# A change to a kernel

A Trainium2 kernel in raw Bass. Each change is traced through the code before it is run; then its result is given, and at the end why.

## The inputs

From the reference program:

~~~python
kernel_name = 'mk_seq_postln_d1_jaxref_r4_c8ba6e'
~~~

The reference program's inputs, by name, type and shape:

~~~text
L0_attn_x: float32 [4, 1024, 512]
L0_attn_Wk: float32 [512, 512]
L0_attn_bk: float32 [512]
L0_attn_Wv: float32 [512, 512]
L0_attn_bv: float32 [512]
L0_attn_Wr: float32 [512, 512]
L0_attn_br: float32 [512]
L0_attn_Wo: float32 [512, 512]
L0_attn_bo: float32 [512]
L0_attn_tmk: float32 [1, 1, 512]
L0_attn_tmv: float32 [1, 1, 512]
L0_attn_tmr: float32 [1, 1, 512]
L0_attn_time_decay: float32 [512]
L0_attn_time_first: float32 [512]
L0_ffn_wg: float32 [512, 8]
L0_ffn_W: float32 [8, 512, 512]
L0_ffn_b: float32 [8, 512]
~~~

## The kernel

This version passes the check below. Parts that the changes do not touch are left out, as marked.

~~~python
from contextlib import ExitStack
import concourse.bass as bass
from concourse import mybir
ALU = mybir.AluOpType
ACT = mybir.ActivationFunctionType
AX_X = mybir.AxisListType.X
F32 = mybir.dt.float32
F32R = mybir.dt.float32r
I32 = mybir.dt.int32
U32 = mybir.dt.uint32
P = 128
BATCH, TIME, H = 4, 1024, 512
EXPERTS = 8
CH = H // P
TB = 512
HALVES = TIME // TB
BLOCKS = BATCH * HALVES
PAIRS = CH // 2
CHUNKS = BLOCKS * CH
TPB = TB // P
TOKENS = BATCH * TIME
# ... lines 22 to 26 left out
MIXED = TILES - FULL + EXPERTS - 1
SORTED = FULL + MIXED
COLS = FULL + LEFT + (FULL + LEFT) % 2
STEPS = TILES - FULL
RING = 6
PART = 8
BIAS_RING = 3
# ... lines 34 to 41 left out
HI, LO = range(2)
SQ, SA, SB = range(3)
VEC_BK, VEC_BV, VEC_BR, VEC_MK, VEC_MV, VEC_MR, VEC_DECAY, VEC_FIRST = range(8)
def wait(eng, sem, value):
    if not isinstance(value, int) or value > 0:
        eng.wait_ge(sem, value)
class Block:
    def __init__(self, i, batch, half, prev=True, prev2=True):
        self.i, self.batch, self.half = i, batch, half
        self.prev, self.prev2 = prev, prev2
def walk(eng, step, block_loop):
    step(Block(0, 0, 0, prev=False, prev2=False))
    step(Block(1, 0, 1, prev2=False))
    with block_loop(1, BATCH - 1) as b:
        step(Block(b * 2, b, 0))
# ... lines 57 to 62 stand in the diff
        def place(name, shape, dtype, at=None):
            size = 4
            for n in shape[1:]:
                size *= n
            size = (size + 31) // 32 * 32
            offset = cursor[0] if at is None else at
            if at is None:
                cursor[0] += size
            return nc.alloc_sbuf_tensor_at(name, shape, dtype, offset=offset)
# ... lines 72 to 76 left out
        w_kvr = [place(f"w_kvr{m}", [P, 2, CH, H], F32R, at=part_at["w", m]) for m in (K, V, R)]
        mixed = [place(f"mixed{m}", [P, 2, CH, TB], F32R, at=part_at["x", m]) for m in (K, V, R)]
        unsplit = [place(f"unsplit{m}", [P, 2, CH, TB], F32, at=part_at["x", m]) for m in (K, V, R)]
        w_e_raw = place("w_e_raw", [P, EXPERTS, CH, H], F32, at=base)
# ... lines 81 to 84 left out
        pad_at = xb_at + 4 * CH * (TB + 1)
        assert pad_at + 3 * 4 * H <= xb_at + mat and pad_at % 32 == 16
        w_e_hi = place("w_e_hi", [P, EXPERTS, CH, H], F32R, at=base + 4 * mat)
        rw_at = base + 6 * mat
        rw = place("rw", [P, HALVES, CH, TB], F32, at=rw_at)
        cursor[0] = base + 8 * mat
        w_o_at = cursor[0]
        w_o = place("w_o", [P, CH, H], F32)
        diff_at = cursor[0]
        diff = place("diff", [P, CH, TB], F32)
        temps_at = cursor[0]
        ee = place("ee", [P, 2, 2, TB], F32)
        evn = place("evn", [P, 2, 2, TB], F32)
        er = place("er", [P, 2, 2, TB], F32)
        e2 = place("e2", [P, 2, TB], F32)
        ev2 = place("ev2", [P, TB], F32)
        state = place("state", [P, 2, 3, TB + 1], F32)
        cursor[0] = max(cursor[0], temps_at + 4 * 11 * 1024)
        rows_at = cursor[0]
# ... lines 104 to 110 stand in the diff
        wdec = place("wdec", [P, CH], F32)
        uw = place("uw", [P, CH], F32)
        nbr = place("nbr", [P, CH], F32)
# ... lines 114 to 121 stand in the diff
        mean = place("mean", [P, 2 * TPB], F32)
        eps_t = place("eps_t", [P, 1], F32)
# ... lines 124 to 126 left out
        ones = place("ones", [P, P], F32R)
# ... lines 128 to 152 left out
        nmr2 = place("nmr2", [P, RING], F32)
        assert cursor[0] <= nc.sbuf_usable_end, cursor[0]
# ... lines 155 to 162 stand in the diff
        e2_at = temps_at + 6 * pair
        state_at = e2_at + pair + 4 * TB
        place_early = [place(f"place_early{n}", [P, PART, P], F32R, at=at) for n, at in enumerate((ee_at, evn_at, er_at))]
        xg = place("xg", [P, RING, ROW], F32, at=temps_at)
        xgT_at = temps_at + 4 * RING * ROW
        xgT = [place(f"xgT{n}", [P, 2, CH, P], F32R, at=xgT_at + n * 2 * 4 * CH * P) for n in range(3)]
        x1T_last = place("x1T_last", [P, 2, CH, P], F32, at=state_at - 2 * 4 * H)
        assert xgT_at + 3 * 2 * 4 * CH * P <= state_at - 2 * 4 * H
        rows_last = place("rows_last", [P, TPB, H], F32, at=state_at)
        yo_at = [state_at + (TPB + n) * 4 * H for n in range(3)] + [rows_at + n * 4 * H for n in range(3)]
        yo = [place(f"yo{n}", [P, H], F32, at=at) for n, at in enumerate(yo_at)]
        assert yo_at[2] + 4 * H <= rows_at
        squares = place("squares", [P, H], F32, at=x1T_at)
# ... lines 176 to 194 left out
        bias = place("bias", [P, BIAS_RING, H], F32, at=cursor[0])
# ... lines 196 to 229 left out
        kb = ctx.enter_context(nc.psum_tensor("kb", [P, TB], F32))
        eb = ctx.enter_context(nc.psum_tensor("eb", [P, TB], F32))
        vb = ctx.enter_context(nc.psum_tensor("vb", [P, TB], F32))
        rb = ctx.enter_context(nc.psum_tensor("rb", [P, TB], F32))
        y_ps = ctx.enter_context(nc.psum_tensor("y_ps", [P, 2, H], F32))
        t_ps = ctx.enter_context(nc.psum_tensor("t_ps", [P, CH, P], F32))
        lists_ps = ctx.enter_context(nc.psum_tensor("lists_ps", [P, H], F32))
        lg_ps = lists_ps[:, 0:TILES * EXPERTS].rearrange("p (t e) -> p t e", e=EXPERTS)
        last_banks = [rb[:], vb[:], y_ps[:, 0, :], y_ps[:, 1, :]]
        late_ps = eb[:, 0:LATE * EXPERTS].rearrange("p (t e) -> p t e", e=EXPERTS)
        turned_ps = [kb[:].rearrange("p (c q) -> p c q", c=CH), t_ps[:]]
        def sem(name):
            return ctx.enter_context(nc.semaphore(name))
# ... lines 243 to 253 stand in the diff
        q_in, ab_in, carried = sem("q_in"), sem("ab_in"), sem("carried")
        q_scanned, d_ready = sem("q_scanned"), sem("d_ready")
# ... lines 256 to 260 left out
        r_capped, den_ready = sem("r_capped"), sem("den_ready")
        den_ln, recip_guess, guess_tried, newton = sem("den_ln"), sem("recip_guess"), sem("guess_tried"), sem("newton")
# ... lines 263 to 269 stand in the diff
        route_const, routed, hot_ready, shifted = sem("route_const"), sem("routed"), sem("hot_ready"), sem("shifted")
        gate_exp, gate_ready, gate_stored = sem("gate_exp"), sem("gate_ready"), [sem(f"gate_stored{n}") for n in range(2)]
        counted, slot_placed, tile_placed, listed = sem("counted"), sem("slot_placed"), sem("tile_placed"), sem("listed")
        ids_ready, tiles_ready, last_loaded, last_stored = (
            sem("ids_ready"), sem("tiles_ready"), sem("last_loaded"), sem("last_stored"))
        we_loaded, we_hi = [sem(f"we_loaded{e}") for e in range(EXPERTS)], sem("we_hi")
        we_split = sem("we_split")
        row_means, row_squared = sem("row_means"), sem("row_squared")
# ... lines 278 to 283 left out
        def wait_apart(eng, sem, value):
            if not isinstance(value, int) or value > 0:
                eng.wait_ge(sem, value)
                if not isinstance(value, int):
                    eng.sem_inc(waits_passed, 1)
        def home(e):
# ... lines 290 to 296 stand in the diff
        we_v = w_experts.rearrange("e (c p) o -> e p c o", p=P)
        out_v = out.rearrange("b t h -> (b t) h")
        @block.sync
        def _(sp):
            def load_x(n, batch, half):
                if half == 0:
# ... lines 303 to 314 stand in the diff
                    sp.dma_start(x1_v[n * TPB + j], rows[:, j]).then_inc(row_stored[j], 16)
            def load_experts(experts):
                for e in experts:
                    sp.dma_start(w_e_raw[:, home(e)], we_v[e]).then_inc(we_loaded[e], 16)
            def step(s):
# ... lines 320 to 328 stand in the diff
                if s.prev:
                    store_rows(m, (0, 1))
            sp.dma_start(vec[:], vectors).then_inc(vec_loaded, 16)
            for hp in range(2):
                half = slice(2 * hp, 2 * hp + 2)
                sp.dma_start(xb[:, half, 1:], xT_v[0, :, half, 0:TB]).then_inc(x_first[hp], 16)
# ... lines 335 to 355 stand in the diff
            sp.wait_ge(k_filled, CHUNKS)
            load_experts((2, 3))
            sp.wait_ge(v_filled, CHUNKS)
            load_experts((4, 5))
# ... lines 360 to 367 stand in the diff
                sp.wait_ge(x1_ready, last * TPB + (j + 1))
                sp.dma_start(x1_v[last * TPB + j], rows_last[:, j]).then_inc(last_stored, 16)
            def load_bias(tile_expert, k, n):
                e = sp.value_load(tile_expert[0:1, bass.ds(k, 1)], min_val=0, max_val=EXPERTS - 1)
                sp.dma_start(bias[:, n], b_experts[bass.ds(e, 1), :].rearrange("u o -> (u o)").partition_broadcast(P)).then_inc(bias_loaded[n], 16)
# ... lines 373 to 397 left out
        def _(pe):
            def project(i, m, c):
                g = i * CH + c
                if m == K:
                    bank, filled = kb[:], k_filled
                    wait(pe, d_ready, g)
                elif m == V:
                    bank, filled = vb[:], v_filled
                    wait(pe, evn_ready, g)
                else:
                    bank, filled = rb[:], r_filled
                    wait(pe, den_ready, g)
# ... lines 410 to 412 left out
                if first and m != K:
                    pe.wait_ge(w_lo, m + 2)
                o = c * P
                k = 0
                for h in range(CH):
                    if first and m == K and h % 2 == 0:
                        pe.wait_ge(w_lo, h // 2 + 1)
                        pe.wait_ge(mixed_lo, h // 2 + 1)
                    for a, bb in ((HI, HI), (HI, LO), (LO, HI)):
                        mm = pe.matmul(bank, w_kvr[m][:, a, h, o:o + P], mixed[m][:, bb, h, :],
# ... lines 423 to 441 stand in the diff
                for c in range(CH):
                    mm = pe.transpose(bank[:, c, :], rows[:, j, c * P:(c + 1) * P], ident[:])
                mm.then_inc(row_turned, 1)
            def logits(n, j, bank):
                if isinstance(n, int) and n == 0 and j == 0:
                    pe.wait_ge(wg_loaded, 16)
                pe.wait_ge(x1T_moved, n * TPB + (j + 1))
                for c in range(CH):
                    mm = pe.matmul(bank, x1T[:, c, :], wgs[:, c, :], start=(c == 0), stop=(c == CH - 1))
                mm.then_inc(logits_done, 1)
            def step(s):
                i, m, m2 = s.i, s.i - 1, s.i - 2
                project(i, V, 1)
                if s.prev2:
                    turn_rows(m2, 0)
                project(i, R, 0)
                if s.prev2:
# ... lines 459 to 493 left out
            before, earlier = last - 1, last - 2
            def count(hot, n, turn):
# ... lines 496 to 498 left out
                pe.matmul(lists_ps[:, n:2 * n], ones[:], hot_all, start=True, stop=True).then_inc(counted, 1)
# ... lines 500 to 516 left out
            project_out(before, 0, 0)
            project(last, R, 3)
            for j in range(1, TPB):
                project_out(before, 0, j)
            def out_last(j):
                bank = last_banks[j]
                pe.wait_ge(wkv_done, last * 2 + 2)
                if j == 0:
                    pe.wait_ge(den_ready, CHUNKS)
                elif j == 1:
# ... lines 527 to 535 stand in the diff
                if j >= 2:
                    pe.wait_ge(x1T_moved, last * TPB + (j - 1))
                for c in range(CH):
                    mm = pe.transpose(last_banks[j % 2][:, c * P:(c + 1) * P], rows_last[:, j, c * P:(c + 1) * P], ident[:])
                mm.then_inc(row_turned, 1)
            def logits_last(j):
                pe.wait_ge(x1T_moved, last * TPB + (j + 1))
                for c in range(CH):
                    mm = pe.matmul(late_ps[:, TPB + j, :], x1T_last[:, j % 2, c, :], wgs[:, c, :], start=(c == 0), stop=(c == CH - 1))
                mm.then_inc(logits_done, 1)
            def list_full():
                for t in range(EARLY):
# ... lines 548 to 550 left out
                    mm = pe.matmul(lists_ps[:, 0:COLS], place_early[t // PART][:, t % PART, :], place_k[:, t, :],
                                   start=(t == 0), stop=(t == EARLY - 1))
                mm.then_inc(listed, 1)
            def list_mixed():
                pe.wait_ge(slot_placed, EARLY // PART + 1)
                pe.wait_ge(tile_placed, 2)
                for t in range(LATE):
                    mm = pe.matmul(lists_ps[:, 0:MIXED], place_late[:, t, :], place_k2[:, t, :],
                                   start=(t == 0), stop=(t == LATE - 1))
                mm.then_inc(listed, 1)
            def turn(k, r, n):
                pe.wait_ge(gathered[n], r * 16 + 16)
                wait(pe, turned_lo, k - 1)
                parity = n % 2
                for c in range(CH):
                    mm = pe.transpose(turned_ps[parity][:, c, :], xg[:, n, c * P:(c + 1) * P], ident[:])
                mm.then_inc(turned, 1)
            def place_of(numbers, k):
                return pe.value_load(numbers[0:1, bass.ds(k, 1)], min_val=0, max_val=EXPERTS - 1)
            def expert(k, n, p, following=()):
# ... lines 571 to 573 left out
                for c in range(CH):
                    for a, w in ((HI, w_e_hi), (HI, w_e_lo), (LO, w_e_hi)):
                        mm = pe.matmul(y_ps[:, n % 2, :], xgT[n % 3][:, a, c, :],
# ... lines 577 to 636 left out
        def _(act):
# ... lines 638 to 653 left out
            def decay(i, c):
# ... lines 655 to 657 left out
                act.activation(eb[:], state[:, c % 2, SQ, 0:TB], ACT.Relu, scale=-1.0).then_inc(e1_arg, 1)
                act.wait_ge(e1_arg, g + 1)
                act.activation(eb[:], eb[:], ACT.Exp, scale=-1.0).then_inc(e1_ready, 1)
            def keep(i, c):
# ... lines 662 to 664 left out
                act.activation(carry[:, c, :], state[:, c % 2, :, TB], ACT.Copy).then_inc(carried, 1)
            def enter_q(c, half, batch):
                src = start_state[:, c, SQ:SQ + 1]
                if half == 1:
                    act.wait_ge(carried, batch * CH + (c + 1))
                    src = carry[:, c, SQ:SQ + 1]
                act.activation(state[:, c % 2, SQ, 0:1], src, ACT.Copy).then_inc(q_in, 1)
            def enter_ab(i, c, half, batch):
                wait(act, num_added, i * CH + (c - 1))
                src = start_state[:, c, SA:SB + 1]
                if half == 1:
                    act.wait_ge(carried, batch * CH + (c + 1))
                    src = carry[:, c, SA:SB + 1]
                act.activation(state[:, c % 2, SA:SB + 1, 0], src, ACT.Copy).then_inc(ab_in, 1)
            def weight_arg(i, c):
# ... lines 680 to 682 left out
                act.activation(ee[:, p, b, :], state[:, b, SQ, 0:TB], ACT.Relu, bias=cap_u[:, c:c + 1]).then_inc(e_arg, 1)
            def weight_now(i, c):
                g = i * CH + c
                act.wait_ge(e_arg, g + 1)
                act.activation(ee[:, c // 2, c % 2, :], ee[:, c // 2, c % 2, :], ACT.Exp, bias=cap27[:], scale=-1.0).then_inc(e_ready, 1)
            def reciprocal_guess(i, p):
                g = i * 2 + p
                act.wait_ge(den_ready, i * CH + (2 * p + 2))
                act.activation(er[:, p], ee[:, p], ACT.Ln, scale=2.0 ** -LN_SHIFT).then_inc(den_ln, 1)
                act.wait_ge(den_ln, g + 1)
                act.activation(er[:, p], er[:, p], ACT.Exp, bias=cap_t[:], scale=-1.0).then_inc(recip_guess, 1)
# ... lines 694 to 700 stand in the diff
                act.wait_ge(nmr_ready, n * 2 + (h + 1))
                for j in range(2 * h, 2 * h + 2):
                    act.activation(rows[:, j], rows[:, j], ACT.Identity, bias=nmr[:, j:j + 1],
                                   scale=rstd[:, j:j + 1]).then_inc(x1_ready, 1)
            def move_turned(n, j, bank=t_ps):
                act.wait_ge(row_turned, n * TPB + (j + 1))
                act.activation(x1T[:], bank[:], ACT.Copy).then_inc(x1T_moved, 1)
# ... lines 708 to 710 left out
            def step(s):
                i, m, m2 = s.i, s.i - 1, s.i - 2
                after = (1 - s.half, s.batch + s.half)
                here = (s.half, s.batch)
                if s.prev:
                    reciprocal_guess(m, 1)
                if s.prev2:
# ... lines 718 to 759 left out
                if s.half == 0:
# ... lines 761 to 774 left out
            for hp in range(2):
                act.wait_ge(w_k_loaded[hp], 16)
# ... lines 777 to 784 stand in the diff
            mix_hi(0, V, 1)
            act.wait_ge(w_loaded[R], 16)
            act.activation(w_kvr[R][:, HI], w_raw[R][:], ACT.Copy).then_inc(w_hi, 1)
# ... lines 788 to 798 left out
            last = BLOCKS - 1
            before, earlier = last - 1, last - 2
            here = (1, BATCH - 1)
            def expert_hi(e):
                act.wait_ge(we_loaded[e], 16)
                act.activation(w_e_hi[:, home(e)], w_e_raw[:, home(e)], ACT.Copy).then_inc(we_hi, 1)
# ... lines 805 to 807 left out
            def squares_of(source, q):
                wait(act, row_squared, q)
                act.activation(ev2[:], source, ACT.Square, bias=mean[:, q:q + 1],
# ... lines 811 to 817 stand in the diff
                act.activation(rstd[:, two], rstd[:, two], ACT.Ln, bias=eps_t[:], scale=1.0 / H).then_inc(var_ln, 1)
                act.wait_ge(var_ln, before * 2 + (h + 1))
                act.activation(rstd[:, two], rstd[:, two], ACT.Exp, scale=-0.5).then_inc(rstd_ready, 1)
                act.wait_ge(rstd_ready, before * 2 + (h + 1))
                act.activation(nmr[:, 2 * h:2 * h + 1], mean[:, 2 * h:2 * h + 1], ACT.Copy, scale=rstd[:, 2 * h:2 * h + 1])
# ... lines 823 to 829 stand in the diff
                act.wait_ge(var_ln, last * 2 + (j + 1))
                act.activation(rstd[:, j:j + 1], rstd[:, j:j + 1], ACT.Exp, scale=-0.5).then_inc(rstd_ready, 1)
                act.wait_ge(rstd_ready, last * 2 + (j + 1))
                act.activation(nmr[:, j:j + 1], mean[:, TPB + j:TPB + j + 1], ACT.Copy, scale=rstd[:, j:j + 1]).then_inc(nmr_ready, 1)
            def norm_last(j):
                act.wait_ge(nmr_ready, last * 2 + (j + 1))
                act.activation(rows_last[:, j], rows_last[:, j], ACT.Identity, bias=nmr[:, j:j + 1],
                               scale=rstd[:, j:j + 1]).then_inc(x1_ready, 1)
            def move_last(j):
                act.wait_ge(row_turned, last * TPB + (j + 1))
                act.activation(x1T_last[:, j % 2], last_banks[j % 2].rearrange("p (c q) -> p c q", c=CH), ACT.Copy).then_inc(x1T_moved, 1)
            reciprocal_guess(before, 1)
# ... lines 842 to 895 left out
            def norm2(k, n):
# ... lines 897 to 903 left out
                act.activation(yo[n][:], yo[n][:], ACT.Identity, bias=nmr2[:, n:n + 1],
                               scale=rstd2[:, n:n + 1]).then_inc(out_ready, 1)
            move_gathered(0, 0)
            move_gathered(1, 1)
            act.wait_ge(y_filled, TILES)
# ... lines 909 to 935 left out
        def _(pool):
            def mix_lo(n, m, hp):
                pool.wait_ge(mixed_hi, n * 6 + (2 * m + hp + 1))
# ... lines 939 to 944 stand in the diff
                pool.wait_ge(b_scanned, g + 1)
                pool.wait_ge(evn_ready, g + 1)
                pool.tensor_tensor(ee[:, p, b, :], ee[:, p, b, :], state[:, b, SB, 0:TB], ALU.add).then_inc(den_added, 1)
                pool.wait_ge(a_scanned, g + 1)
                pool.tensor_tensor(evn[:, p, b, :], evn[:, p, b, :], state[:, b, SA, 0:TB], ALU.add).then_inc(num_added, 1)
            def step(s):
# ... lines 951 to 956 left out
                mix_lo(i + 1, K, 1)
# ... lines 958 to 963 stand in the diff
            pool.affine_select(out=ident[:], in_=ident[:], compare_op=ALU.not_equal, fill=1.0, base=0,
                               pattern=[[-1, P]], channel_multiplier=1).then_inc(ident_ready, 1)
# ... lines 966 to 977 left out
            rc[-1].then_inc(ident_zero, 1)
            pool.wait_ge(ident_zero, 2)
# ... lines 980 to 982 left out
            pool.affine_select(out=behind[:], in_=filled[:], compare_op=ALU.is_gt, fill=-1.0, base=0,
                               pattern=[[1, P]], channel_multiplier=-1).then_inc(ident_zero, 1)
            pool.wait_ge(ident_zero, 3)
            pool.memset(filled[:], 1.0).then_inc(ident_zero, 1)
            pool.wait_ge(ident_zero, 4)
            pool.tensor_copy(ones[:], filled[:]).then_inc(route_const, 1)
            for hp in range(2):
                pool.wait_ge(w_hi, hp + 1)
                half = slice(2 * hp, 2 * hp + 2)
                pool.tensor_tensor(w_kvr[K][:, LO, half], w_raw[K][:, half], w_kvr[K][:, HI, half].bitcast(F32), ALU.subtract).then_inc(w_lo, 1)
# ... lines 993 to 998 stand in the diff
            mix_lo(last, R, 1)
            for c in range(CH):
                leave(last, c)
            def gather(k):
                if k >= RING:
                    pool.wait_ge(y_taken, TILES + k - RING + 3)
# ... lines 1005 to 1008 left out
            def scatter(k):
                pool.wait_ge(out_ready, k + 1)
                row_ids = ids_full[:, k, :] if k < FULL else ids_mixed[:, k - FULL, :]
                pool.indirect_dma_start(
                    out=out_v, out_offset=bass.IndirectOffsetOnAxis(ap=row_ids, axis=0),
                    in_=yo[k % RING][:], in_offset=None, bounds_check=TOKENS - 1, oob_is_err=False).then_inc(scattered[k % RING], 16)
            def late_rows():
                pool.wait_ge(ids_ready, 2)
                pool.wait_ge(zero_stored, 16)
# ... lines 1018 to 1036 left out
        def _(dve):
# ... lines 1038 to 1076 left out
            def scan_num(i, c):
                g = i * CH + c
                dve.wait_ge(ev2_ready, g + 1)
                dve.tensor_tensor_scan(state[:, c % 2, SA, 1:], eb[:], ev2[:],
                                       state[:, c % 2, SA, 0:1], ALU.mult, ALU.add).then_inc(a_scanned, 1)
            def weigh_now(i, c):
# ... lines 1083 to 1086 left out
                dve.scalar_tensor_tensor(out=evn[:, c // 2, c % 2, :], in0=vb[:], scalar=vec[:, VEC_BV, c:c + 1],
                                         in1=ee[:, c // 2, c % 2, :], op0=ALU.add, op1=ALU.mult).then_inc(evn_ready, 1)
# ... lines 1089 to 1092 left out
            def denominator(i, c):
# ... lines 1094 to 1096 left out
                dve.scalar_tensor_tensor(out=ee[:, c // 2, c % 2, :], in0=rb[:], scalar=1.0, in1=ee[:, c // 2, c % 2, :],
                                         op0=ALU.add, op1=ALU.mult).then_inc(den_ready, 1)
            def try_guess(i, p):
                g = i * 2 + p
                dve.wait_ge(recip_guess, g + 1)
                dve.tensor_tensor(ee[:, p], ee[:, p], er[:, p], ALU.mult).then_inc(guess_tried, 1)
            def refine(i, p):
                g = i * 2 + p
                dve.wait_ge(guess_tried, g + 1)
                dve.scalar_tensor_tensor(out=er[:, p], in0=ee[:, p], scalar=2.0, in1=er[:, p],
                                         op0=ALU.subtract, op1=ALU.mult).then_inc(newton, 1)
            def result(i, half, p):
                g = i * 2 + p
                dve.wait_ge(newton, g + 1)
                if not isinstance(i, int) or i > 1:
                    dve.wait_ge(y_filled, (i - 1) * TPB)
# ... lines 1113 to 1140 stand in the diff
                scan_den(i, c)
                scan_num(i, c)
            def step(s):
# ... lines 1144 to 1147 left out
                if s.prev2:
                    shift(m2, 1)
                if s.prev:
                    try_guess(m, 1)
                    refine(m, 1)
                    result(m, 1 - s.half, 1)
# ... lines 1154 to 1168 left out
                result(i, s.half, 0)
# ... lines 1170 to 1178 left out
                if s.prev:
                    shift(m, 0)
                    add_rows(m, 2)
                mix_matrix(i + 1, R, 0)
                mix_matrix(i + 1, R, 1)
                cap_gate(i, 3)
                if s.prev:
# ... lines 1186 to 1200 stand in the diff
            dve.tensor_scalar(nbr[:], vec[:, VEC_BR, :], -1.0, None, ALU.mult).then_inc(vec_ready, 1)
            dve.wait_ge(decay_exp, 1)
            dve.tensor_scalar(wdec[:], wdec[:], -1.0, None, ALU.mult).then_inc(vec_ready, 1)
# ... lines 1204 to 1206 left out
            dve.tensor_scalar(cap_u[:], uw[:], -1.0, EXPONENT_CAP, ALU.mult, ALU.add).then_inc(vec_ready, 1)
            dve.wait_ge(vec_ready, 4)
            dve.sem_inc(y_taken, 2)
            dve.memset(xb[:, :, 0:1], 0.0).then_inc(x_padded, 1)
            dve.wait_ge(x_padded, 1)
            for hp in range(2):
                half = slice(2 * hp, 2 * hp + 2)
                dve.wait_ge(x_first[hp], 16)
                dve.tensor_tensor(diff[:, half], xb[:, half, 1:], xb[:, half, 0:TB], ALU.subtract).then_inc(diffed, 1)
                dve.wait_ge(diffed, hp + 1)
                mix_matrix(0, K, hp)
            def first_lo(m, hp):
                dve.wait_ge(mixed_hi, 2 * m + hp + 1)
                dve.tensor_tensor(mixed[m][:, LO, 2 * hp:2 * hp + 2, :], unsplit[m][:, LO, 2 * hp:2 * hp + 2, :],
# ... lines 1221 to 1235 stand in the diff
            walk(dve, step, dve.Fori)
            last = BLOCKS - 1
            before, earlier = last - 1, last - 2
# ... lines 1239 to 1247 left out
            def largest(t, n, bank, out):
                dve.wait_ge(logits_done, t + n)
                link(dve.tensor_reduce(mx[:, t:t + n], bank, AX_X, ALU.max))
                dve.tensor_tensor(out[:], bank, over(mx[:, t:t + n, None], [P, n, EXPERTS]), ALU.subtract).then_inc(shifted, 1)
# ... lines 1252 to 1274 left out
            def place_tiles(part, t, n, columns):
# ... lines 1276 to 1278 left out
                dve.tensor_tensor(part[:], part[:].bitcast(F32), over(token1[:, t:t + n, None], shape), ALU.mult).then_inc(tile_placed, 1)
            def tile_experts(n, ends_of, edges, compared, expert_i, slot_i):
# ... lines 1281 to 1284 left out
                link(dve.tensor_scalar(moved_e[:, 0:n], tile_e[:, 0:n], 2.0, float(EXPERTS), ALU.is_lt, ALU.mult))
# ... lines 1286 to 1289 left out
            def add_last(j):
                dve.wait_ge(last_loaded, TPB * 16)
                dve.wait_ge(y_filled, last * TPB + (j + 1))
                q = TPB + j
                dve.scalar_tensor_tensor(out=rows_last[:, j], in0=rows_last[:, j], scalar=1.0, in1=last_banks[j],
# ... lines 1295 to 1309 stand in the diff
                dve.tensor_tensor(w_e_lo[:, p], w_e_raw[:, p], w_e_hi[:, p].bitcast(F32), ALU.subtract).then_inc(we_split, 1)
# ... lines 1311 to 1316 left out
            def early_ranks():
                dve.wait_ge(counted, 1)
                link(dve.tensor_tensor_scan(flat(work_early), flat(seg_early), early_counts[1], 0.0, ALU.mult, ALU.add))
# ... lines 1320 to 1353 left out
            dve.wait_ge(mixed_f32, BLOCKS * 6)
# ... lines 1355 to 1364 left out
            refine(last, 0)
            result(last, 1, 0)
# ... lines 1367 to 1387 stand in the diff
                place_slots(place_early[n], n * PART, PART)
# ... lines 1389 to 1391 left out
            link(dve.tensor_tensor(left_end[:], ranked[:, 1, :], taken[:], ALU.subtract))
            link(dve.tensor_tensor(n_left[:], counts[:, 0, 1:], n_taken[:], ALU.subtract))
# ... lines 1394 to 1551 left out
~~~

## The check

Each version is built for the chip and then run in the instruction-level simulator with its race detector on. The run must end, and the outputs must be finite and agree with the reference within bounds. A version can fail by a data race, a semaphore race, a deadlock, NaN or inf, wrong values, a read of memory that it has not written, or a refusal by the build. The simulator fills memory that was never written with NaN and refuses most reads of bytes that still belong to an earlier tile. The race detector takes semaphore waits and drains, with what follows from them, as order. Queue order serves between TensorE's matmuls and transposes, except in the row-tile case below; on another engine it does not order a compute instruction's write after an earlier compute instruction's read, whatever the distance. It also counts as data races, when nothing orders them, two engines on one PSUM bank and 32-partition quadrant, reads included; two matmuls from different row tiles of one tiling mode into one bank and quadrant; and two Pool instructions in which different Q7 cores both read or both write the same 16 partitions, the cores being counted from each operand's start partition. A wait on an engine's compute instruction covers its earlier compute instructions. Most reads of SBUF or PSUM bytes last written under another tensor's name are refused, padding included.

## Change 1, to the kernel above

~~~diff
--- before.py
+++ after.py
@@ -57,6 +57,7 @@
         step(Block(b * 2 + 1, b, 1))
     step(Block(BLOCKS - 2, BATCH - 1, 0))
 def build(nc, x, xT, w_square, w_experts, vectors, bo, b_experts, wg, out):
+    x_biased = nc.dram_tensor("x_biased", [TOKENS, H], F32, kind="Internal").ap()
     x1_rows = nc.dram_tensor("x1_rows", [TOKENS + 1, ROW], F32, kind="Internal").ap()
     with ExitStack() as ctx:
         cursor = [0]
@@ -104,7 +105,6 @@
         rows = place("rows", [P, TPB, H], F32)
         x1T_at = cursor[0]
         x1T = place("x1T", [P, CH, P], F32)
-        bo2 = place("bo2", [P, H], F32R)
         ident = place("ident", [P, P], F32)
         vec = place("vec", [P, 8, CH], F32)
         wgs = place("wgs", [P, CH, EXPERTS], F32)
@@ -114,8 +114,6 @@
         cap_u = place("cap_u", [P, CH], F32)
         start_state = place("start_state", [P, CH, 3], F32)
         carry = place("carry", [P, CH, 3], F32)
-        bn = place("bn", [P, TPB, 6], F32)
-        stats = place("stats", [P, TPB, 2], F32)
         rstd = place("rstd", [P, TPB], F32)
         nmr = place("nmr", [P, TPB], F32)
         row_sum = place("row_sum", [P, 2 * TPB], F32)
@@ -155,8 +153,6 @@
         filled = place("filled", [P, P], F32, at=x1T_at)
         w_raw = [place(f"w_raw{m}", [P, CH, H], F32, at=at)
                  for m, at in enumerate((temps_at, temps_at + 4 * 4 * TB, temps_at + 4 * 8 * TB))]
-        b_raw = place("b_raw", [1, H], F32, at=pad_at + 16)
-        b_split = place("b_split", [1, 2, H], F32R, at=pad_at + 16 + 4 * H)
         zero_row = place("zero_row", [1, ROW], F32, at=rw_at)
         pair = 4 * 2 * TB
         ee_at, evn_at, er_at = temps_at, temps_at + 2 * pair, temps_at + 4 * pair
@@ -243,11 +239,11 @@
         waits_passed = sem("waits_passed")
         vec_loaded, w_loaded = sem("vec_loaded"), {n: sem(f"w_loaded{n}") for n in (V, R, O)}
         x_first, w_k_loaded = [sem(f"x_first{n}") for n in range(2)], [sem(f"w_k_loaded{n}") for n in range(2)]
-        bias_zero = sem("bias_zero")
-        wg_loaded, bias_moved, zero_stored = sem("wg_loaded"), sem("bias_moved"), sem("zero_stored")
+        x_copied, x_summed = sem("x_copied"), sem("x_summed")
+        wg_loaded, zero_stored = sem("wg_loaded"), sem("zero_stored")
         consts_set, decay_exp, vec_ready = sem("consts_set"), sem("decay_exp"), sem("vec_ready")
-        w_hi, w_lo, b_hi, b_lo = sem("w_hi"), sem("w_lo"), sem("b_hi"), sem("b_lo")
-        ident_zero, ident_ready, bo_loaded = sem("ident_zero"), sem("ident_ready"), sem("bo_loaded")
+        w_hi, w_lo = sem("w_hi"), sem("w_lo")
+        ident_zero, ident_ready = sem("ident_zero"), sem("ident_ready")
         x_loaded, x_padded, diffed, mixed_f32 = sem("x_loaded"), sem("x_padded"), sem("diffed"), sem("mixed_f32")
         mixed_hi, mixed_lo = sem("mixed_hi"), sem("mixed_lo")
         k_filled, v_filled, r_filled = sem("k_filled"), sem("v_filled"), sem("r_filled")
@@ -263,7 +259,7 @@
         wkv_done = sem("wkv_done")
         row_loaded = [sem(f"row_loaded{j}") for j in range(TPB)]
         row_stored = [sem(f"row_stored{j}") for j in range(TPB)]
-        y_filled, y_taken, bn_done, stats_done = sem("y_filled"), sem("y_taken"), sem("bn_done"), sem("stats_done")
+        y_filled, y_taken, squares_done, stats_done = sem("y_filled"), sem("y_taken"), sem("squares_done"), sem("stats_done")
         row_turned, x1T_moved = sem("row_turned"), sem("x1T_moved")
         var_ln, rstd_ready, nmr_ready, x1_ready = sem("var_ln"), sem("rstd_ready"), sem("nmr_ready"), sem("x1_ready")
         logits_done = sem("logits_done")
@@ -290,7 +286,9 @@
             return (e + EXPERTS - 2) % EXPERTS
         block = ctx.enter_context(nc.Block())
         xT_v = xT.rearrange("b (c p) t -> b p c t", p=P)
-        x_v = x.rearrange("b (n p) h -> (b n) p h", p=P)
+        x_block = x.rearrange("b (n q) h -> (b n) q h", q=TB)
+        sum_block = x_biased.rearrange("(n q) h -> n q h", q=TB)
+        sum_v = x_biased.rearrange("(n p) h -> n p h", p=P)
         x1_v = x1_rows[0:TOKENS, 0:H].rearrange("(n p) h -> n p h", p=P)
         gate_v = x1_rows[0:TOKENS, H:].rearrange("(n p) u -> p n u", p=P)
         w_v = w_square.rearrange("m (c p) o -> m p c o", p=P)
@@ -303,12 +301,14 @@
                     sp.dma_start(xb[:, :, 1:], xT_v[batch, :, :, 0:TB]).then_inc(x_loaded, 16)
                 else:
                     sp.dma_start(xb[:], xT_v[batch, :, :, TB - 1:]).then_inc(x_loaded, 16)
+            def copy_block(n):
+                sp.dma_start(sum_block[n], x_block[n]).then_inc(x_copied, 16)
             def load_rows(n, tiles, first=False):
                 for j in tiles:
                     if not first:
                         wait_apart(sp, row_turned, n * TPB + (j + 1 - TPB))
                         wait_apart(sp, row_stored[j], n * 16)
-                    sp.dma_start(rows[:, j], x_v[n * TPB + j]).then_inc(row_loaded[j], 16)
+                    sp.dma_start(rows[:, j], sum_v[n * TPB + j]).then_inc(row_loaded[j], 16)
             def store_rows(n, tiles):
                 for j in tiles:
                     wait_apart(sp, x1_ready, n * TPB + (j + 1))
@@ -320,9 +320,12 @@
                 i, m = s.i, s.i - 1
                 wait_apart(sp, mixed_f32, i * 6 + 6)
                 load_x(i + 1, s.batch + s.half, 1 - s.half)
+                copy_block(i + 1)
                 if not s.prev:
+                    sp.wait_ge(x_summed, 16)
                     load_rows(0, range(TPB), first=True)
                 if s.prev2:
+                    wait_apart(sp, x_summed, m * 16 + 16)
                     load_rows(m, (0, 1))
                     store_rows(i - 2, (2, 3))
                     load_rows(m, (2, 3))
@@ -335,21 +338,18 @@
             for hp in range(2):
                 half = slice(2 * hp, 2 * hp + 2)
                 sp.dma_start(w_raw[K][:, half], w_v[K][:, half]).then_inc(w_k_loaded[hp], 16)
-            sp.dma_start(b_raw[:], bo).then_inc(bo_loaded, 16)
             for n in (V, R):
                 sp.dma_start(w_raw[n][:], w_v[n]).then_inc(w_loaded[n], 16)
             sp.dma_start(w_o[:], w_v[O]).then_inc(w_loaded[O], 16)
             sp.dma_start(wgs[:], wg.rearrange("(c p) e -> p c e", p=P)).then_inc(wg_loaded, 16)
             sp.wait_ge(consts_set, 1)
             sp.dma_start(x1_rows[TOKENS:TOKENS + 1, :], zero_row[:]).then_inc(zero_stored, 16)
-            sp.wait_ge(b_lo, 1)
-            sp.wait_ge(bias_zero, 1)
-            for s in range(2):
-                sp.dma_start(bo2[s:s + 1, :].bitcast(F32), b_split[:, s, :].bitcast(F32)).then_inc(bias_moved, 16)
+            copy_block(0)
             walk(sp, step, sp.Fori)
             last = BLOCKS - 1
             sp.wait_ge(mixed_f32, BLOCKS * 6)
             load_experts((0, 1))
+            sp.wait_ge(x_summed, last * 16)
             load_rows(last - 1, (0, 1))
             store_rows(last - 2, (2, 3))
             load_rows(last - 1, (2, 3))
@@ -360,8 +360,9 @@
             sp.wait_ge(gate_ready, 1)
             sp.dma_start(gate_v[:, 0:EARLY], gate[:, 0:EARLY, :]).then_inc(gate_stored[0], 16)
             sp.wait_ge(num_added, CHUNKS)
+            sp.wait_ge(x_summed, BLOCKS * 16)
             for j in range(TPB):
-                sp.dma_start(rows_last[:, j], x_v[last * TPB + j]).then_inc(last_loaded, 16)
+                sp.dma_start(rows_last[:, j], sum_v[last * TPB + j]).then_inc(last_loaded, 16)
             load_experts((6, 7))
             store_rows(last - 1, range(TPB))
             def store_last(j):
@@ -423,19 +424,15 @@
                                        start=(k == 0), stop=(k == 3 * CH - 1))
                         k += 1
                 mm.then_inc(filled, 1)
-            def bias_out(bank):
-                pe.matmul(bank, ones[:], bo2[:], start=True, stop=False)
             def project_out(n, half, j):
                 pe.wait_ge(wkv_done, n * 2 + 2)
                 pe.wait_ge(y_taken, n * TPB + (j + 1))
                 if isinstance(n, int) and n == 0 and j == 0:
                     pe.wait_ge(w_loaded[O], 16)
-                    pe.wait_ge(bias_moved, 32)
                     pe.wait_ge(route_const, 1)
-                bias_out(y_ps[:, j % 2, :])
                 for c in range(CH):
                     mm = pe.matmul(y_ps[:, j % 2, :], rw[:, half, c, j * P:(j + 1) * P], w_o[:, c, :],
-                                   start=False, stop=(c == CH - 1))
+                                   start=(c == 0), stop=(c == CH - 1))
                 mm.then_inc(y_filled, 1)
             def turn_rows(n, j, bank=t_ps):
                 pe.wait_ge(x1_ready, n * TPB + (j + 1))
@@ -527,9 +524,8 @@
                     pe.wait_ge(evn_ready, CHUNKS)
                 else:
                     pe.wait_ge(y_taken, last * TPB + (j - 1))
-                bias_out(bank)
                 for c in range(CH):
-                    mm = pe.matmul(bank, rw[:, HALVES - 1, c, j * P:(j + 1) * P], w_o[:, c, :], start=False, stop=(c == CH - 1))
+                    mm = pe.matmul(bank, rw[:, HALVES - 1, c, j * P:(j + 1) * P], w_o[:, c, :], start=(c == 0), stop=(c == CH - 1))
                 mm.then_inc(y_filled, 1)
             def turn_last(j):
                 pe.wait_ge(x1_ready, last * TPB + (j + 1))
@@ -694,7 +690,13 @@
             def deviation(n, h):
                 two = slice(2 * h, 2 * h + 2)
                 act.wait_ge(stats_done, n * TPB + (2 * h + 2))
-                act.activation(rstd[:, two], stats[:, two, 1], ACT.Ln, bias=eps_t[:]).then_inc(var_ln, 1)
+                wait(act, logits_done, n * TPB)
+                for j in range(2 * h, 2 * h + 2):
+                    wait_apart(act, squares_done, n * TPB + j)
+                    act.activation(x1T[:].rearrange("p c q -> p (c q)"), rows[:, j], ACT.Square, bias=mean[:, j:j + 1],
+                                   accum_out=rstd[:, j:j + 1]).then_inc(squares_done, 1)
+                wait_apart(act, squares_done, n * TPB + (2 * h + 2))
+                act.activation(rstd[:, two], rstd[:, two], ACT.Ln, bias=eps_t[:], scale=1.0 / H).then_inc(var_ln, 1)
                 act.wait_ge(var_ln, n * 2 + (h + 1))
                 act.activation(rstd[:, two], rstd[:, two], ACT.Exp, scale=-0.5).then_inc(rstd_ready, 1)
             def norm(n, h):
@@ -777,8 +779,6 @@
                 act.activation(w_kvr[K][:, HI, 2 * hp:2 * hp + 2], w_raw[K][:, 2 * hp:2 * hp + 2], ACT.Copy).then_inc(w_hi, 1)
             mix_hi(0, K, 0)
             mix_hi(0, K, 1)
-            act.wait_ge(bo_loaded, 16)
-            act.activation(b_split[:, HI], b_raw[:], ACT.Copy).then_inc(b_hi, 1)
             act.wait_ge(w_loaded[V], 16)
             act.activation(w_kvr[V][:, HI], w_raw[V][:], ACT.Copy).then_inc(w_hi, 1)
             mix_hi(0, V, 0)
@@ -811,7 +811,7 @@
                                accum_out=rstd[:, q % TPB:q % TPB + 1]).then_inc(row_squared, 1)
             def deviation_before(h):
                 two = slice(2 * h, 2 * h + 2)
-                act.wait_ge(row_means, h + 1)
+                act.wait_ge(stats_done, before * TPB + (2 * h + 2))
                 squares_of(rows[:, 2 * h], 2 * h)
                 squares_of(rows[:, 2 * h + 1], 2 * h + 1)
                 act.wait_ge(row_squared, 2 * h + 2)
@@ -823,7 +823,7 @@
                 act.activation(nmr[:, 2 * h + 1:2 * h + 2], mean[:, 2 * h + 1:2 * h + 2], ACT.Copy,
                                scale=rstd[:, 2 * h + 1:2 * h + 2]).then_inc(nmr_ready, 1)
             def deviation_last(j):
-                act.wait_ge(row_means, j + 3)
+                act.wait_ge(row_means, j + 1)
                 squares_of(rows_last[:, j], TPB + j)
                 act.wait_ge(row_squared, TPB + j + 1)
                 act.activation(rstd[:, j:j + 1], rstd[:, j:j + 1], ACT.Ln, bias=eps_t[:], scale=1.0 / H).then_inc(var_ln, 1)
@@ -939,6 +939,10 @@
                 pool.tensor_tensor(mixed[m][:, LO, 2 * hp:2 * hp + 2, :], unsplit[m][:, LO, 2 * hp:2 * hp + 2, :],
                                    mixed[m][:, HI, 2 * hp:2 * hp + 2, :].bitcast(F32),
                                    ALU.subtract).then_inc(mixed_lo, 1)
+            def add_out_bias(n):
+                wait_apart(pool, x_copied, n * 16 + 16)
+                pool.dma_start(sum_block[n], bo[0:1, :].rearrange("u h -> (u h)").partition_broadcast(TB),
+                               accum_op=ALU.add).then_inc(x_summed, 16)
             def leave(i, c):
                 g = i * CH + c
                 p, b = c // 2, c % 2
@@ -958,6 +962,7 @@
                 leave(i, 2)
                 mix_lo(i + 1, V, 0)
                 mix_lo(i + 1, V, 1)
+                add_out_bias(i + 1)
                 leave(i, 3)
             pool.memset(ident[:], 0.0).then_inc(ident_zero, 1)
             pool.wait_ge(ident_zero, 1)
@@ -993,6 +998,7 @@
             for m in (V, R):
                 pool.wait_ge(w_hi, m + 2)
                 pool.tensor_tensor(w_kvr[m][:, LO], w_raw[m][:], w_kvr[m][:, HI].bitcast(F32), ALU.subtract).then_inc(w_lo, 1)
+            add_out_bias(0)
             walk(pool, step, pool.Fori)
             last = BLOCKS - 1
             mix_lo(last, R, 0)
@@ -1113,28 +1119,23 @@
                 dve.wait_ge(num_added, i * CH + (2 * p + 2))
                 dve.scalar_tensor_tensor(out=rw[:, half, 2 * p:2 * p + 2, :], in0=evn[:, p], scalar=-1.0,
                                          in1=er[:, p], op0=ALU.mult, op1=ALU.mult).then_inc(wkv_done, 1)
-            def add_rows(n, j, bank=None):
+            def add_rows(n, j):
                 dve.wait_ge(row_loaded[j], n * 16 + 16)
                 dve.wait_ge(y_filled, n * TPB + (j + 1))
-                dve.tensor_tensor(rows[:, j], rows[:, j], y_ps[:, j % 2, :] if bank is None else bank, ALU.add).then_inc(y_taken, 1)
+                dve.scalar_tensor_tensor(out=rows[:, j], in0=rows[:, j], scalar=1.0, in1=y_ps[:, j % 2, :],
+                                         op0=ALU.mult, op1=ALU.add, accum_out=row_sum[:, j:j + 1]).then_inc(y_taken, 1)
+            def average(n, h):
+                two = slice(2 * h, 2 * h + 2)
+                dve.wait_ge(y_taken, n * TPB + (2 * h + 4))
+                dve.tensor_scalar(mean[:, two], row_sum[:, two], -1.0 / H, None, ALU.mult).then_inc(stats_done, 2)
             def shift(n, h):
                 two = slice(2 * h, 2 * h + 2)
                 dve.wait_ge(rstd_ready, n * 2 + (h + 1))
-                dve.scalar_tensor_tensor(out=nmr[:, two], in0=stats[:, two, 0], scalar=-1.0, in1=rstd[:, two],
-                                         op0=ALU.mult, op1=ALU.mult).then_inc(nmr_ready, 1)
-            def statistics(n, j):
-                dve.wait_ge(y_taken, n * TPB + (j + 3))
-                dve.bn_stats(bn[:, j, :], rows[:, j]).then_inc(bn_done, 1)
-            def aggregate(n, j):
-                wait_apart(dve, bn_done, n * TPB + (j + 1))
-                dve.bn_aggr(stats[:, j, :], bn[:, j, :]).then_inc(stats_done, 1)
+                dve.tensor_tensor(nmr[:, two], mean[:, two], rstd[:, two], ALU.mult).then_inc(nmr_ready, 1)
             def add_two(n, h):
                 add_rows(n, 2 * h)
                 add_rows(n, 2 * h + 1)
-                statistics(n, 2 * h)
-                statistics(n, 2 * h + 1)
-                aggregate(n, 2 * h)
-                aggregate(n, 2 * h + 1)
+                average(n, h)
             def recurrence(i, c):
                 weigh_entry(i, c)
                 weigh_now(i, c)
@@ -1186,15 +1187,11 @@
                     add_rows(m, 3)
                 denominator(i, 3)
                 if s.prev:
-                    statistics(m, 2)
-                    statistics(m, 3)
-                    aggregate(m, 2)
-                    aggregate(m, 3)
+                    average(m, 1)
             cs = [dve.memset(zero_row[:], 0.0), dve.memset(start_state[:], 0.0),
                   dve.memset(eps_t[:], EPS), dve.memset(cap_t[:], -LN_SHIFT * LN2), dve.memset(cap27[:], EXPONENT_CAP),
                   dve.memset(one_t[:], 1.0)]
             cs[-1].then_inc(consts_set, 1)
-            dve.memset(bo2[:].bitcast(F32), 0.0).then_inc(bias_zero, 1)
             dve.wait_ge(consts_set, 1)
             dve.wait_ge(vec_loaded, 16)
             dve.tensor_scalar(start_state[:, :, SQ], vec[:, VEC_BK, :], -1.0, START, ALU.mult, ALU.add)
@@ -1221,15 +1218,12 @@
                                   mixed[m][:, HI, 2 * hp:2 * hp + 2, :].bitcast(F32), ALU.subtract).then_inc(mixed_lo, 1)
             first_lo(K, 0)
             first_lo(K, 1)
-            dve.wait_ge(b_hi, 1)
-            dve.tensor_tensor(b_split[:, LO], b_raw[:], b_split[:, HI].bitcast(F32), ALU.subtract).then_inc(b_lo, 1)
             mix_matrix(0, V, 0)
             mix_matrix(0, V, 1)
             first_lo(V, 0)
             first_lo(V, 1)
             mix_matrix(0, R, 0)
             mix_matrix(0, R, 1)
-            dve.wait_ge(bias_moved, 32)
             dve.wait_ge(zero_stored, 16)
             running_max(0, 0)
             distance(0, 0)
@@ -1295,15 +1289,6 @@
                                          op0=ALU.mult, op1=ALU.add, accum_out=row_sum[:, q:q + 1]).then_inc(y_taken, 1)
                 dve.wait_ge(y_taken, last * TPB + (j + 3))
                 dve.tensor_scalar(mean[:, q:q + 1], row_sum[:, q:q + 1], -1.0 / H, None, ALU.mult).then_inc(row_means, 1)
-            def add_before(j):
-                dve.wait_ge(row_loaded[j], before * 16 + 16)
-                dve.wait_ge(y_filled, before * TPB + (j + 1))
-                dve.scalar_tensor_tensor(out=rows[:, j], in0=rows[:, j], scalar=1.0, in1=y_ps[:, j % 2, :],
-                                         op0=ALU.mult, op1=ALU.add, accum_out=row_sum[:, j:j + 1]).then_inc(y_taken, 1)
-            def average_before(h):
-                two = slice(2 * h, 2 * h + 2)
-                dve.wait_ge(y_taken, before * TPB + (2 * h + 4))
-                dve.tensor_scalar(mean[:, two], row_sum[:, two], -1.0 / H, None, ALU.mult).then_inc(row_means, 1)
             def expert_lo(e):
                 p = home(e)
                 dve.wait_ge(we_hi, e + 1)
@@ -1367,21 +1352,21 @@
             cap_gate(last, 2)
             denominator(last, 2)
             recurrence(last, 3)
-            add_before(0)
+            add_rows(before, 0)
             cap_gate(last, 3)
             early_counts_of_tiles()
             denominator(last, 3)
-            add_before(1)
-            average_before(0)
+            add_rows(before, 1)
+            average(before, 0)
             early_limits()
             gates(0, EARLY, gate_e, 1)
             try_guess(last, 1)
             refine(last, 1)
             result(last, 1, 1)
-            add_before(2)
+            add_rows(before, 2)
             early_columns()
-            add_before(3)
-            average_before(1)
+            add_rows(before, 3)
+            average(before, 1)
             split_dest(0, EARLY)
             place_tiles(place_k, 0, EARLY, COLS)
             for n in range(EARLY // PART):
~~~

### Trace

1. Inventory, in the diff's order.
- `x_biased`: new internal DRAM tensor [4096, 512].
- `bo2`, `bn`, `stats`, `b_raw`, `b_split` go, so SBUF shrinks.
- New semaphores `x_copied`, `x_summed`. `bias_zero`, `bias_moved`, `b_hi`, `b_lo`, `bo_loaded` go. `bn_done` becomes `squares_done`.
- New views `x_block`, `sum_block` (512 rows each) and `sum_v` (128 rows each).
- SP: `copy_block(n)` copies x to `x_biased`. Row loads read `sum_v`. New waits on `x_summed`.
- PE: the bias matmul goes, and c == 0 now carries `start`.
- ACT: `deviation` takes Square with an accumulator, with `x1T` as scratch output.
- ACT: the last-block waits are renumbered.
- Pool: `add_out_bias(n)` is an accumulating DMA into `sum_block[n]`.
- DVE: `add_rows` writes `row_sum`, `average` writes `mean`, `shift` uses `mean`. The bn calls and the `before` variants go.

2. Removed waits. The waits on `bias_moved` in PE and DVE, on `b_lo` and `bias_zero` in SP, on `bo_loaded` in ACT and on `b_hi` in DVE all leave together with their increments. No printed line still waits on a removed name.

3. PSUM groups. Does the output group still clear its bank? `start=(c == 0)` with `stop=(c == CH - 1)` covers 4 matmuls, each over the full [128, 512] bank. The first one overwrites and the others add. `out_last` has the same form. This closes.

4. Counts on DVE. `y_taken` starts at 2 through `dve.sem_inc(y_taken, 2)`. After rows 0 and 1 of block 0 it is 4, and `average(0, 0)` waits for 0 + 0 + 4. After rows 2 and 3 it is 6, and `average(0, 1)` waits for 6. `stats_done` rises by 2 each time, so `deviation(0, 0)` waits for 2 and `deviation(0, 1)` for 4. For `before` = 6, `deviation_before(0)` waits for 26, which is 24 + 2. `row_means` now counts only last-block rows, so `j + 1` fits.

5. Values. `mean` holds −sum/512, Square adds it as bias, and the accumulator gives the sum of squared deviations. Ln with scale 1/H and bias eps, then Exp at −0.5, gives rstd. `shift` gives −mean·rstd. These agree with the earlier quantities.

6. Reuse of `mean` and `row_sum`. Can `average(n, h)` overwrite `mean` while block n−1 still reads it? ACT's Square reads come before `rstd_ready`, on which DVE waits in `shift(n-1, h)`. DVE's own read in `shift` comes before `add_rows(n, ...)`, and `average` waits on the `y_taken` of those adds, so the wait covers the earlier read. Closed.

7. `x1T` as scratch. ACT waits `logits_done, n * TPB`, so PE has finished reading `x1T` for blocks before n. Each Square waits on the one before it through `squares_done`: n = 0 waits for 0 (skipped), then 1, and so on. The place of `deviation` relative to `move_turned` lies in the omitted lines 718 to 759, so a possible cycle through `logits_done` cannot be judged here. For `rstd`, the accumulator write comes after the readers of block n−1, through `x1_ready`, the transposes and the logits. Closed as far as the lines are printed.

8. DRAM counts. SP step 0 asks `x_summed` ≥ 16 for block 0. Step 2 asks (2−1)·16+16 = 32 for block 1. After the walk, `last * 16` = 112 serves block 6 and 128 serves block 7. Pool adds block 0 before the walk and block i+1 in step i, up to block 7 in step 6. Totals match, and no cycle follows from them: `add_out_bias(0)` needs only `copy_block(0)`, which SP issues before its walk.

9. Does `x_copied` ≥ 16 mean that block 0 has been copied? SP issues:
`copy_block(0)`
then, in step 0, `wait_apart(sp, mixed_f32, i * 6 + 6)`, that is 6, then `load_x(1, ...)`, then `copy_block(1)`, and only then `sp.wait_ge(x_summed, 16)`.
Both copies do `.then_inc(x_copied, 16)`. The sole printed waiter is Pool's `wait_apart(pool, x_copied, n * 16 + 16)`.

10. Is copy 0 known to be complete before copy 1 is issued? `mixed_f32` reaching 6 comes from DVE's mixes of block 0: `mix_matrix(0, K, hp)`, `mix_matrix(0, V, ...)`, `mix_matrix(0, R, ...)`. Those rest on `x_first`, vectors and the hi/lo parts. No printed line there waits on `x_copied` or `x_summed`. The DVE wait that followed them was for `bias_moved` and is gone; `zero_stored` concerns another DMA. So both copies can be in flight at once on one semaphore. The Trainium skill's DMA page says that completion is not FIFO per issuing engine, and warns that two DMAs in flight on one semaphore let the later one's increments fill the earlier one's count. Thus Pool's wait for 16 can be met by copy 1, in whole or in part. That is not closed by the queue.

11. The consequence: the accumulate on `sum_block[0]` reads bytes that copy 0 may not have written, so a data hazard follows from the same cause. The hazard arises at the semaphore itself, before the accumulate touches the data.

12. Does this persist? In step 2 SP issues copy 3 before waiting for `x_summed` ≥ 32, which covers only blocks 0 and 1. Copy 2 may still be in flight. The same looseness recurs in the loop.

13. `x_summed`. Pool issues `add_out_bias(0)`, then in step 0 `add_out_bias(1)` after `x_copied` ≥ 32, with no wait for the first accumulate. SP issues copy 1 before it waits on `x_summed`, so nothing holds add 1 behind add 0. SP's wait for 16 can likewise be met by add 1's increments. This is a second instance of the same fault.

14. Legality of the accumulate. It is issued from Pool, which the Trainium skill's DMA page requires for accumulation. Source and destination are F32, the source is a broadcast, which may repeat, and each destination element is named once. Whether the builder takes `partition_broadcast(TB)` with 512 copies is not shown, and nothing printed refuses it.

15. Weighing. Arithmetic, PSUM groups, vector reuse and totals hold. The shared `x_copied` is met first, at Pool's wait before the walk, with copies 0 and 1 unordered on every schedule. `x_summed` follows it. The forecast is a semaphore race; a data race report on `x_biased` is the nearest alternative, and the unseen ACT order is a lesser risk.

Verdict before the run: it fails with a semaphore race (chance of passing: 12 in 100).

### Result

The version failed with a semaphore race.

~~~text
SemaphoreRace: SP (I-201) increments semaphore 109:x_copied from 16 to 32 and is not ordered after Pool (I-5712)'s wait for it >= 16, which can be met by SP (I-198) (incremented it to 16) and also by this update: on hardware the wait may pass after either.
~~~

## Trying a fix

Steps 9 and 10 found this: SP I-198 and I-201 are copies 0 and 1, and Pool I-5712 waits for 16 on `x_copied`. Each copy must wait for its predecessor's full count. `add_out_bias` has the same slip on `x_summed`, so both helpers need such a wait.

~~~diff
--- before.py
+++ after.py
@@ -303,4 +303,5 @@
                     sp.dma_start(xb[:], xT_v[batch, :, :, TB - 1:]).then_inc(x_loaded, 16)
             def copy_block(n):
+                wait_apart(sp, x_copied, n * 16)
                 sp.dma_start(sum_block[n], x_block[n]).then_inc(x_copied, 16)
             def load_rows(n, tiles, first=False):
@@ -942,4 +943,5 @@
             def add_out_bias(n):
                 wait_apart(pool, x_copied, n * 16 + 16)
+                wait_apart(pool, x_summed, n * 16)
                 pool.dma_start(sum_block[n], bo[0:1, :].rearrange("u h -> (u h)").partition_broadcast(TB),
                                accum_op=ALU.add).then_inc(x_summed, 16)
~~~

Copy n now issues only after `x_copied` reaches 16n, and accumulate n only after `x_summed` reaches 16n, so each later increment follows those that an earlier wait counted. Block 0 adds no wait, and each wait needs only an earlier DMA, so no cycle appears. The main remaining risk is a second fault that the first hid: `x1T` as scratch in `deviation`, whose place in the ACT step is left out. Chance of passing: 72 in 100.

The patched version passed the check.

The run confirms both waits together, with no cycle, and the left-out ACT order raised no fault; neither wait was tested alone, and nothing was run on a chip. The patch cures the fault. It gives up overlap of a copy or accumulate with its predecessor. "Each copy must wait for its predecessor's full count" is too strong: SP could instead wait for `x_summed` to reach 16(i + 1) before `copy_block(i + 1)`. By the printed code that one wait would order the accumulates as well, since accumulate i + 1 needs copy i + 1, so "both helpers need such a wait" is too strong too. That form was not run.

## Why change 1 failed

For a wait for at least a count, an increment outside that count is safe when it is ordered after the wait or after the increments that the wait counted. Copy 1's increment was ordered after neither Pool's wait for 16 nor copy 0's increment, which is what the message reports. Before the change, row loads read the input x directly, and each row slot had its own `row_loaded[j]`, so neither counter existed. A run on a chip can give wrong output: the accumulate may run while part of copy 0 is still to land, and that later write loses the bias.

The trace in hindsight. Steps 9 and 10 decided it, by the reported cause. The counts recount: 4, 6, 26, 32, 112 and 128.

Step 13's second fault, on `x_summed`, is real by the printed lines but was not reported. The patched version orders each accumulate after the one before it, so the fault is absent there, though no run showed it alone. Step 12's recurrence is gone too, since copy 3 now waits for copy 2.

Step 7 rested on left-out lines. The patched version keeps that ACT code, so the simulator finds no cycle there. Step 14's doubt about `partition_broadcast(TB)` is settled: the program was built and simulated. The stale accumulate of step 11 was not run to a wrong value.

To carry over. When a change puts repeated DMAs on one counting semaphore and a wait counts only some of them, check that each DMA outside that count is issued only after the full count of those inside it has been waited for, or after the consumer's wait has passed. DMAs that are only ever waited for by their total, such as the four on `last_loaded`, need no order among themselves for this. A wait on unrelated progress, such as `mixed_f32` here, does not order them.
